# Random-feature attention with normalisation, then context-conditioned linear and FP6-quantised layers

A Trainium2 kernel in raw Bass, and a series of changes to it. Each change is traced through the code, then its result is given.

The function attention walks a fixed list of steps per batch on the tensor, scalar and vector engines, while sync loads inputs and stores normalised rows to normed, and gpsimd splits x into high and low parts and computes the norm's powers. The function context_and_quantised then takes 32 pairs of 128-row tiles through a ring of eight xs slots: sync loads a pair, the tensor engine transposes and multiplies, vector and gpsimd quantise, and scalar normalises in place. Both functions run a first body, a loop and a tail, so that work of one trip overlaps the next. Inside these main blocks cross-engine order is set by explicit semaphore counts, and context_and_quantised has one x_loaded and one stored semaphore per ring slot.

## The inputs

The reference program's inputs, by name, type and shape:

~~~text
x: float32 [8, 1024, 512]
ctx_2048: float32 [8, 64, 1024]
mask_BxS2_if0: int32 [8, 64]
L0_attn_proj_mat: float32 [32, 128]
L0_attn_Wq: float32 [512, 512]
L0_attn_bq: float32 [512]
L0_attn_Wk: float32 [512, 512]
L0_attn_bk: float32 [512]
L0_attn_Wv: float32 [512, 512]
L0_attn_bv: float32 [512]
L0_attn_Wo: float32 [512, 512]
L0_attn_bo: float32 [512]
L0_xattn_W_in: float32 [512, 512]
L0_xattn_b_in: float32 [512]
L0_xattn_g_res: float32 [512]
L0_xattn_g_init: float32 [1024]
L0_ffn_weight: float32 [512, 512]
L0_ffn_bias: float32 [512]
~~~

## The kernel

This version passes the check below. Parts that the changes do not touch are left out, as marked.

~~~python
from contextlib import ExitStack
import numpy as np
import concourse.bass as bass
from concourse import mybir
from concourse.alu_op_type import AluOpType as ALU
F32 = mybir.dt.float32
F32R = mybir.dt.float32r
BF16 = mybir.dt.bfloat16
I32 = mybir.dt.int32
ACT = mybir.ActivationFunctionType
AX_X = mybir.AxisListType.X
P = 128
BATCH, SEQ, D = 8, 1024, 512
HEADS, DH, MAP = 16, 32, 128
PATCHES, DCTX = 64, 1024
KD = D // P
CHUNK = 512
TPC = CHUNK // P
CHUNKS = SEQ // CHUNK
HPG = P // DH
GROUPS = HEADS // HPG
UNIT = 1024
HALF = UNIT // HPG
KUNITS = CHUNKS * GROUPS * 2
UNITS = 2 * KUNITS
ROW = D + 1
RMS_COL = D
LN_EPS = 1e-5
RMS_EPS = 1e-5
ROUND = 12582912.0
TWO_PI = float(np.nextafter(np.float32(2 * np.pi), np.float32(0)))
HALF_PI = float(np.float32(np.pi / 2))
TURNS = 1.0 / (2 * np.pi * np.sqrt(DH))
BLOCK = 32
FP6_MAX = 7.5
SCALE_MIN = 1e-30
NBLK = D // BLOCK
FP6_ROUND = 1.5 * 2.0 ** 20
EXPONENT = 0x7F800000
MAGNITUDE = 0x7FFFFFFF
class Order:
# ... lines 42 to 54 left out
    def at(self, i, mode, step, back=0):
        return i * self.n + self.place(mode, step, back)
    def ring(self, mode, step, depth):
        assert self.n % depth == 0 and self.left % depth == 0
        return self.place(mode, step) % depth
def wait(eng, sem, value):
    if isinstance(value, int) and value <= 0:
        return
    eng.wait_ge(sem, value)
def attention_steps():
    K = lambda c, g: ("k", c, g)
    Q = lambda c, g: ("q", c, g)
    V = lambda c, t: ("v", c, t)
    W = lambda c, t: ("wo", c, t)
    kv = lambda u: ("kv", u)
    out = lambda u: ("out", u)
    after = {
        0: [V(0, 1), V(0, 2)], 1: [K(0, 1), V(0, 3)], 2: [kv(0), W(1, 0)], 3: [K(0, 2), kv(1), W(1, 1)],
        4: [kv(2), W(1, 2)], 5: [K(0, 3), kv(3), W(1, 3)], 6: [kv(4), ("stats", 1)], 7: [K(1, 0), kv(5)],
        8: [kv(6), V(1, 0), V(1, 1), ("norm", 1)], 9: [K(1, 1), kv(7), V(1, 2), V(1, 3)], 10: [kv(8)],
        11: [K(1, 2), kv(9)], 12: [kv(10)], 13: [K(1, 3), kv(11)], 14: [kv(12)], 15: [Q(0, 0), kv(13)],
        16: [kv(14)], 17: [kv(15), ("kvsave",), Q(0, 1)], 18: [("kvt", 0), ("kvt", 1), out(16)],
        19: [Q(0, 2), out(17)], 20: [out(18)], 21: [Q(0, 3), out(19)], 22: [out(20)], 23: [Q(1, 0), out(21)],
        24: [out(22)], 25: [Q(1, 1), out(23)], 26: [W(0, 0), W(0, 1)],
        27: [Q(1, 2), W(0, 2), W(0, 3), out(24)], 28: [out(25), out(26), ("stats", 0)],
        29: [Q(1, 3), out(27)], 30: [out(28), ("norm", 0)], 31: [out(29)],
    }
    steps = [("last_features",), K(0, 0), out(30), V(0, 0), out(31)]
    for s in range(UNITS):
        steps += [("phase", s)] + after[s] + [("fold", s)]
    left = {("last_features",), out(30), out(31), ("stats", 1), ("norm", 1)} | {W(1, t) for t in range(TPC)}
    return steps, left
def attention(nc, x, xT, WqT, bq, WkT, bk, WvT, bv, WoT, bo, proj, eye, normed):
    steps, left = attention_steps()
    GEMM = ("k", "q", "v", "wo", "out", "kvt")
# ... lines 90 to 93 left out
    with ctx:
        sb = lambda name, shape, dt=F32: ctx.enter_context(nc.sbuf_tensor(name, shape, dt))
        ps = lambda name, shape: ctx.enter_context(nc.psum_tensor(name, shape, F32))
        sem = lambda name: ctx.enter_context(nc.semaphore(name))
# ... lines 98 to 100 left out
        proj_lo = sb("proj_lo", [P, 2, MAP], F32R)
        bias = {"k": sb("bk_col", [P, GROUPS]), "q": sb("bq_col", [P, GROUPS])}
        bv_all = sb("bv_all", [P, D])
        bo_all = sb("bo_all", [P, D])
        ident = sb("ident", [P, P])
        half_power = sb("half_power", [P, 2, TPC])
        eps = sb("eps", [P, 2, TPC])
        zero = sb("zero", [P, 1])
        with ExitStack() as pre:
            stage = {m: pre.enter_context(nc.sbuf_tensor(f"w{m}_stage", [P, KD, D], F32)) for m in "kvqo"}
            pstage = pre.enter_context(nc.sbuf_tensor("proj_stage", [P, 2, MAP], F32))
            psem = lambda name: pre.enter_context(nc.semaphore(name))
            w_in = {m: psem(f"w{m}_in") for m in "kvqo"}
            const_in, zeroed, proj_in, scaled = psem("const_in"), psem("zeroed"), psem("proj_in"), psem("scaled")
            hi_done, lo_done = psem("w_hi_done"), psem("w_lo_done")
            block = pre.enter_context(nc.Block())
            @block.sync
            def _(sp):
                for m, w in zip("kvqo", (WkT, WvT, WqT, WoT)):
                    sp.dma_start(stage[m][:], w.rearrange("(k p) o -> p k o", p=P)).then_inc(w_in[m], 16)
                sp.wait_ge(zeroed, 1)
                for r in range(HPG):
                    sp.dma_start(pstage[DH * r:DH * r + DH, r % 2, :], proj).then_inc(proj_in, 16)
            @block.scalar
            def _(act):
                act.dma_start(bias["k"][:], bk).then_inc(const_in, 16)
                act.dma_start(bias["q"][:], bq).then_inc(const_in, 16)
                act.dma_start(bv_all[:], bv.rearrange("(a n) -> a n", a=1).to_broadcast([P, D])).then_inc(const_in, 16)
                act.dma_start(bo_all[:], bo.rearrange("(a n) -> a n", a=1).to_broadcast([P, D])).then_inc(const_in, 16)
                act.dma_start(ident[:], eye).then_inc(const_in, 16)
                act.wait_ge(const_in, 16 * 5)
            @block.vector
            def _(dve):
                dve.memset(pstage[:], 0.0).then_inc(zeroed, 1)
                dve.memset(half_power[:, 0, :], -0.5)
                dve.memset(half_power[:, 1, :], 0.5)
                dve.memset(eps[:, 0, :], LN_EPS)
                dve.memset(eps[:, 1, :], RMS_EPS)
                dve.memset(zero[:], 0.0)
                for n, m in enumerate("kvqo"):
                    dve.wait_ge(w_in[m], 16)
                    dve.tensor_copy(whi[m][:], stage[m][:]).then_inc(hi_done, 1)
                    dve.wait_ge(hi_done, n + 1)
                    dve.tensor_tensor(wlo[m][:], stage[m][:], whi[m][:].bitcast(F32), ALU.subtract)
                dve.wait_ge(proj_in, 16 * HPG)
                dve.tensor_scalar(pstage[:], pstage[:], TURNS, None, ALU.mult).then_inc(scaled, 1)
                dve.wait_ge(scaled, 1)
                dve.tensor_copy(proj_hi[:], pstage[:]).then_inc(hi_done, 1)
                dve.wait_ge(hi_done, 5)
                dve.tensor_tensor(proj_lo[:], pstage[:], proj_hi[:].bitcast(F32), ALU.subtract).then_inc(lo_done, 1)
# ... lines 151 to 159 left out
        kv_cols = sb("kv_cols", [P, 2, D])
        att_hi = sb("att_hi", [P, GROUPS, CHUNK], F32R)
        att_lo = sb("att_lo", [P, GROUPS, CHUNK], F32R)
        res = sb("res", [P, TPC, ROW])
        stats = sb("stats", [P, TPC, 6])
        moments = sb("moments", [P, TPC, 2])
        counted = sb("counted", [P, 1])
        ln = sb("ln", [P, 6, TPC])
        phases = ps("phases", [P, 2, UNIT])
        kv_sum = ps("kv_sum", [P, GROUPS, 2 * MAP])
        bank = [ps(f"bank{r}", [P, D]) for r in range(2)]
        xt_loaded, x_loaded, stored = sem("xt_loaded"), sem("x_loaded"), sem("stored")
        split_hi, x_split = sem("split_hi"), sem("x_split")
# ... lines 173 to 182 left out
        LAST = BATCH
        def runs(mode, step):
            return (step in left) if mode == "tail" else (mode == "loop" or step not in left)
        block = ctx.enter_context(nc.Block())
        @block.sync
        def _(sp):
            def load_xt(k):
                wait(sp, x_split, k)
                sp.dma_start(xt_raw[:], xT_v[k]).then_inc(xt_loaded, 16)
            def load_x(k):
                wait(sp, stored, 16 * k)
                sp.dma_start(res[:, :, 0:D], x_v[k]).then_inc(x_loaded, 16)
            def store(k):
                sp.wait_ge(normed_ready, k + 1)
                sp.dma_start(normed_v[k], res[:]).then_inc(stored, 16)
            def batch(i, mode):
                if mode == "tail":
                    store(2 * i - 1)
                    sp.wait_ge(stored, 16 * 2 * LAST)
                    return
                if mode == "first":
                    load_xt(0)
                load_xt(2 * i + 1)
                if mode != "first":
                    store(2 * i - 1)
                load_x(2 * i)
                if mode != "last":
                    load_xt(2 * i + 2)
                store(2 * i)
                load_x(2 * i + 1)
            batch(0, "first")
            with sp.Fori(1, LAST - 1) as i:
                batch(i, "loop")
            batch(LAST - 1, "last")
            batch(LAST, "tail")
        @block.gpsimd
        def _(pool):
            def split(i, c, mode):
                k = 2 * i + c
                pool.wait_ge(xt_loaded, 16 * (k + 1))
                if mode != "first":
                    pool.wait_ge(product_done, order.at(i, mode, ("q", c, GROUPS - 1), back=1) + 1)
                for n in range(KD):
                    last = pool.tensor_tensor(xt_hi[c][:, n, :], xt_raw[:, n, :], zero[:].to_broadcast([P, CHUNK]), ALU.add)
                last.then_inc(split_hi, 1)
                pool.wait_ge(split_hi, k + 1)
                for n in range(KD):
                    last = pool.tensor_tensor(xt_lo[c][:, n, :], xt_raw[:, n, :], xt_hi[c][:, n, :].bitcast(F32), ALU.subtract)
                last.then_inc(x_split, 1)
            def add_bias(k):
                pool.wait_ge(x_loaded, 16 * (k + 1))
                for t in range(TPC):
                    last = pool.tensor_tensor(res[:, t, 0:D], res[:, t, 0:D], bo_all[:], ALU.add)
                last.then_inc(x_biased, 1)
            LN_STEPS = 7
            def powers(k):
                var = moments[:, :, 1]
                shifted, rstd, vr, square, inv, scale = (ln[:, n, :] for n in range(6))
                base = k * LN_STEPS
                def step(n, instruction):
                    instruction.then_inc(ln_step, 1)
                    pool.wait_ge(ln_step, base + n)
                pool.wait_ge(moments_done, k + 1)
                step(1, pool.tensor_tensor(shifted, var, eps[:, 0, :], ALU.add))
                step(2, pool.tensor_tensor(rstd, shifted, half_power[:, 0, :], ALU.pow))
                step(3, pool.tensor_tensor(vr, var, rstd, ALU.mult))
                step(4, pool.tensor_tensor(square, vr, rstd, ALU.mult))
                step(5, pool.tensor_tensor(shifted, square, eps[:, 1, :], ALU.add))
                step(6, pool.tensor_tensor(inv, shifted, half_power[:, 0, :], ALU.pow))
                step(7, pool.tensor_tensor(scale, rstd, inv, ALU.mult))
                pool.tensor_tensor(res[:, :, RMS_COL:RMS_COL + 1].rearrange("p t o -> p (t o)"), shifted,
                                   half_power[:, 1, :], ALU.pow).then_inc(ln_ready, 1)
            def batch(i, mode):
                if mode == "tail":
                    powers(2 * i - 1)
                    return
                if mode == "first":
                    split(i, 0, mode)
                split(i, 1, mode)
                if mode != "first":
                    powers(2 * i - 1)
                add_bias(2 * i)
                if mode != "last":
                    split(i + 1, 0, "loop")
                powers(2 * i)
                add_bias(2 * i + 1)
            batch(0, "first")
            with pool.Fori(1, LAST - 1) as i:
                batch(i, "loop")
            batch(LAST - 1, "last")
            batch(LAST, "tail")
        @block.tensor
        def _(pe):
# ... lines 276 to 281 left out
            def batch(i, mode):
                def freed(*places):
                    wait(pe, bank_free, i * order.n + max(places) + 1)
                for s in steps:
                    if not runs(mode, s):
# ... lines 287 to 305 left out
                    elif kind == "phase":
                        u = s[1]
                        U = UNITS * i + u
# ... lines 309 to 372 left out
        def _(act):
            def features(i, mode, u):
                U = UNITS * i + u
# ... lines 376 to 387 left out
            def batch(i, mode):
                for s in steps:
# ... lines 390 to 394 left out
                    elif kind == "phase":
                        u = s[1]
                        U = UNITS * i + u
# ... lines 398 to 425 left out
        def _(dve):
            def batch(i, mode):
                for s in steps:
# ... lines 429 to 439 left out
                    elif kind == "fold":
                        u = s[1]
                        U = UNITS * i + u
# ... lines 443 to 456 left out
                    elif kind == "v":
                        _, c, t = s
                        dve.wait_ge(product_done, n + 1)
                        if mode != "first":
                            dve.wait_ge(feat_used, KUNITS * (i - 1) + 8 * c + 8)
                        dve.tensor_tensor(v[c][:, t, :], b[:], bv_all[:], ALU.add).then_inc(bank_free, 1)
                    elif kind == "kvsave":
                        dve.wait_ge(feat_used, KUNITS * i + KUNITS)
                        dve.tensor_scalar(kv_rows[:], kv_sum[:], 1.0 / MAP, None, ALU.mult).then_inc(kv_saved, 1)
                    elif kind == "kvt":
                        dve.wait_ge(product_done, n + 1)
# ... lines 468 to 482 left out
                    elif kind == "stats":
                        k = 2 * i if s not in left else 2 * i - 1
                        dve.wait_ge(bank_free, order.at(i, mode, ("wo", s[1], TPC - 1)) + 1)
                        for t in range(TPC):
                            last = dve.bn_stats(stats[:, t, :], res[:, t, 0:D])
                        last.then_inc(stats_done, 1)
                        dve.wait_ge(stats_done, k + 1)
                        dve.tensor_scalar(counted[:], stats[:, 0, 0:1], 1.0, None, ALU.mult)
                        for t in range(TPC):
                            last = dve.bn_aggr(moments[:, t, :], stats[:, t, :])
                        last.then_inc(moments_done, 1)
                    elif kind == "norm":
                        k = 2 * i if s not in left else 2 * i - 1
                        dve.wait_ge(ln_ready, k + 1)
# ... lines 497 to 504 left out
PAIR = 2
TILES = range(PAIR)
PAIRS = BATCH * SEQ // (PAIR * P)
PPB = SEQ // (PAIR * P)
BODY_BATCHES = 2
BODY = BODY_BATCHES * PPB
BODIES = PAIRS // BODY
LIN, QUANT, BACK, FFN = 1, 2, 3, 4
RING = BODY
def slot_steps(s):
    new_batch = s % PPB == 0
    steps = [("select", s)] * new_batch
    steps += [("lin", s - LIN, t) for t in TILES]
    steps += [("turn", s, t) for t in TILES]
    steps += [("patch", s), ("count", s), ("choose", s), ("table", s)] * new_batch
# ... lines 520 to 525 left out
def context_and_quantised(nc, normed, ctx_in, lens, WinT, b_in, g_res, g_init, Wf, bf, eye, triangle, decay, places, out):
    slots = [slot_steps(s) for s in range(BODY)]
    GEMM = ("lin", "turn", "ffn", "back")
# ... lines 529 to 533 left out
    with ctx:
        sb = lambda name, shape, dt=F32: ctx.enter_context(nc.sbuf_tensor(name, shape, dt))
        ps = lambda name, shape: ctx.enter_context(nc.psum_tensor(name, shape, F32))
        sem = lambda name: ctx.enter_context(nc.semaphore(name))
# ... lines 538 to 551 left out
        with ExitStack() as pre:
            pt = lambda name, shape, dt=F32: pre.enter_context(nc.sbuf_tensor(name, shape, dt))
            psem = lambda name: pre.enter_context(nc.semaphore(name))
# ... lines 555 to 567 left out
            def _(sp):
                sp.dma_start(wf_stage[:], Wf.rearrange("(k p) i -> p k i", p=P)).then_inc(wf_in, 16)
                sp.dma_start(win_stage[:], WinT.rearrange("(k p) o -> p k o", p=P)).then_inc(win_in, 16)
                sp.dma_start(g_res_col[:], g_res).then_inc(win_in, 16)
            @block.scalar
            def _(act):
                loads = [(ident[:], eye), (triangle_sb[:], triangle), (lens_i[:], lens), (b_in_all[:], row(b_in, D, P)),
                         (bf_all[:], row(bf, D, P)), (g_init_all[:], row(g_init, D, PATCHES)), (decay_sb[:], decay),
                         (places_sb[:], row(places, SEQ, PATCHES))]
                loads += [(patch_of_row[h * PATCHES:(h + 1) * PATCHES, :], places[0:PATCHES].rearrange("(p a) -> p a", a=1))
                          for h in range(P // PATCHES)]
                for to, of in loads:
                    act.dma_start(to, of).then_inc(const_in, 16)
                act.wait_ge(const_in, 16 * len(loads))
                for k in range(KD):
                    act.wait_ge(turned, k + 1)
                    last = act.activation(wf_hi[:, k, :], bank[k][:], ACT.Identity)
                    last.then_inc(hi_done, 1)
            CONSTS = 16 * 10
            @block.vector
            def _(dve):
                done = [0]
                def chain(instruction):
                    done[0] += 1
                    instruction.then_inc(own, 1)
                    dve.wait_ge(own, done[0])
                dve.memset(ones[:], 1.0)
                dve.memset(minus_half[:], -0.5)
                dve.memset(moments[:], 1.0)
                dve.wait_ge(wf_in, 16)
                flat = lambda a: a[:].rearrange("p k i -> p (k i)")
                blocks = lambda a: flat(a).rearrange("p (b j) -> p b j", j=BLOCK)
                wide = lambda a: a[:].unsqueeze(2).to_broadcast([P, KD * NBLK, BLOCK])
                chain(dve.tensor_reduce(wscale[:], blocks(wf_stage), AX_X, ALU.max, apply_absolute_value=True))
                chain(dve.tensor_scalar(wscale[:], wscale[:], 1.0 / FP6_MAX, SCALE_MIN, ALU.mult, ALU.max))
                chain(dve.reciprocal(winv[:], wscale[:]))
                chain(dve.tensor_tensor(blocks(wf_stage), blocks(wf_stage), wide(winv), ALU.mult))
                chain(dve.tensor_scalar(flat(wround).bitcast(I32), flat(wf_stage).bitcast(I32), EXPONENT, None, ALU.bitwise_and))
                chain(dve.tensor_scalar(flat(wround), flat(wround), 1.0, FP6_ROUND, ALU.max, ALU.mult))
                chain(dve.tensor_tensor(flat(wq), flat(wf_stage), flat(wround), ALU.add))
                chain(dve.tensor_tensor(flat(wq), flat(wq), flat(wround), ALU.subtract))
                chain(dve.tensor_tensor(flat(wtie), flat(wq), flat(wf_stage), ALU.subtract))
                chain(dve.scalar_tensor_tensor(flat(wtie), flat(wround), 2.0 ** -4 / FP6_ROUND, flat(wtie), ALU.mult, ALU.is_equal))
                chain(dve.scalar_tensor_tensor(flat(wtie), flat(wround), 2.0 ** -3 / FP6_ROUND, flat(wtie), ALU.mult, ALU.mult))
                chain(dve.tensor_tensor(flat(wq), flat(wq), flat(wtie), ALU.subtract))
                dve.tensor_tensor(blocks(wq), blocks(wq), wide(wscale), ALU.mult).then_inc(wf_ready, 1)
                dve.wait_ge(win_in, 32)
                for k in range(KD):
                    last = dve.tensor_scalar(win_stage[:, k, :], win_stage[:, k, :], g_res_col[:, k:k + 1], None, ALU.mult)
                chain(last)
                chain(dve.tensor_copy(win_hi[:], win_stage[:]))
                dve.tensor_tensor(win_lo[:], win_stage[:], win_hi[:].bitcast(F32), ALU.subtract)
                dve.wait_ge(const_in, CONSTS)
                dve.tensor_copy(lens_f[:], lens_i[:]).then_inc(lens_ready, 1)
                dve.wait_ge(ends_summed, 1)
                chain(dve.tensor_scalar(ends[:], counts[0:PATCHES, 0:BATCH], -1.0, None, ALU.add))
                chain(dve.tensor_scalar(wrapped[:], ends[:], 0.0, float(SEQ), ALU.is_lt, ALU.mult))
                chain(dve.tensor_tensor(ends[:], ends[:], wrapped[:], ALU.add))
                for k in range(KD):
                    dve.wait_ge(hi_done, k + 1)
                    dve.tensor_tensor(wf_lo[:, k, :], bank[k][:], wf_hi[:, k, :].bitcast(F32), ALU.subtract)
            @block.tensor
            def _(pe):
                pe.wait_ge(const_in, CONSTS)
                pe.wait_ge(wf_ready, 1)
                for k in range(KD):
                    for o in range(KD):
                        last = pe.transpose(bank[k][:, o * P:(o + 1) * P], wq[:, o, k * P:(k + 1) * P], ident[:])
                    last.then_inc(turned, 1)
                pe.wait_ge(lens_ready, 1)
                pe.matmul(counts[0:PATCHES, 0:BATCH], triangle_sb[:], lens_f[:], start=True, stop=True).then_inc(ends_summed, 1)
# ... lines 639 to 644 left out
        grid = sb("grid", [P, PAIR * D])
        quantised = sb("quantised", [P, PAIR * D])
        scale = sb("scale", [P, PAIR * NBLK])
        inv = sb("inv", [P, PAIR * NBLK])
        stats = sb("stats2", [P, 2 * PAIR, 6])
        shifted = sb("shifted", [P, 2 * PAIR])
        ready_stats = sb("ready_stats", [P, 1])
        rstd = sb("rstd", [P, 2 * PAIR])
        shift = sb("shift", [P, 2 * PAIR])
        at_end = sb("at_end", [PATCHES, SEQ], BF16)
        is_end = sb("is_end", [P, SEQ])
        ended = sb("ended", [P, SEQ])
        chosen = [sb(f"chosen{b}", [P, SEQ], F32R) for b in range(BODY_BATCHES)]
        context = sb("context", [PATCHES, DCTX])
        squares = sb("squares", [PATCHES, DCTX])
        square_sum, mean_square, ctx_inv = sb("square_sum", [PATCHES, 1]), sb("mean_square", [PATCHES, 1]), sb("ctx_inv", [PATCHES, 1])
        patch = sb("patch", [PATCHES, D])
        table = sb("table", [P, D])
        table_parts = [sb(f"table_parts{b}", [P, D], F32R) for b in range(BODY_BATCHES)]
        x_loaded = [sem(f"x2_loaded{r}") for r in range(RING)]
        stored = [sem(f"stored2_{r}") for r in range(RING)]
        context_in = sem("context_in")
        product_done, bank_free, hi_ready = sem("product2_done"), sem("bank2_free"), sem("hi2_ready")
        at_end_ready, summed, mean_square_ready, ctx_inv_ready = sem("at_end_ready"), sem("square_summed"), sem("mean_square_ready"), sem("ctx_inv_ready")
        patch_ready, counted, counts_read, ended_ready, clipped = sem("patch_ready"), sem("counted"), sem("counts_read"), sem("ended_ready"), sem("clipped")
        chosen_ready, table_done, table_read, table_hi, table_ready = sem("chosen_ready"), sem("table_done"), sem("table_read"), sem("table_hi"), sem("table_ready")
        peak_ready, scale_known, scale_ready, y_ready = sem("peak_ready"), sem("scale_known"), sem("scale_ready"), sem("y_ready")
        exponent_ready, grid_ready, rounded, q_ready, d_ready = sem("exponent_ready"), sem("grid_ready"), sem("rounded2"), sem("q_ready"), sem("d_ready")
# ... lines 673 to 676 left out
        def runs(mode, step):
            return step[1] < 0 if mode == "tail" else (mode == "loop" or step[1] >= 0)
# ... lines 679 to 682 left out
        def slots_of(mode):
            return enumerate(slots[:FFN] if mode == "tail" else slots)
        block = ctx.enter_context(nc.Block())
        @block.sync
        def _(sp):
            def body(i, mode):
                for s, _ in slots_of(mode):
                    if mode != "tail":
                        if s % PPB == 0:
                            b = BODY_BATCHES * i + s // PPB
                            wait(sp, patch_ready, b)
                            sp.dma_start(context[:], ctx_in[b]).then_inc(context_in, 16)
                        if mode != "first":
                            sp.wait_ge(stored[s % RING], 16 * i)
                        sp.dma_start(xs[s % RING][:], normed_v[BODY * i + s]).then_inc(x_loaded[s % RING], 16)
                    if mode != "first" or s >= FFN:
                        k = BODY * i + s - FFN
                        sp.wait_ge(normed3, PAIR * (k + 1))
                        sp.dma_start(out_v[k], xs[(s - FFN) % RING][:, :, 0:D]).then_inc(stored[(s - FFN) % RING], 16)
                if mode == "tail":
                    for r in range(RING):
                        sp.wait_ge(stored[r], 16 * BODIES)
            body(0, "first")
            with sp.Fori(1, BODIES) as i:
                body(i, "loop")
            body(BODIES, "tail")
        @block.gpsimd
        def _(pool):
            wide = lambda a: a[:].unsqueeze(2).to_broadcast([P, PAIR * NBLK, BLOCK])
            blocks = lambda a: a[:].rearrange("p (b j) -> p b j", j=BLOCK)
            def body(i, mode):
                for s, steps in slots_of(mode):
                    for step in steps:
                        kind, k = step[0], step[1]
                        pair = BODY * i + k
                        if kind == "select" and mode != "tail":
                            pool.wait_ge(mean_square_ready, BODY_BATCHES * i + k // PPB + 1)
                            pool.tensor_tensor(ctx_inv[:], mean_square[:], minus_half[0:PATCHES, 0:1], ALU.pow).then_inc(ctx_inv_ready, 1)
                        elif kind == "scale" and runs(mode, step):
                            pool.wait_ge(scale_ready, pair + 1)
                            if mode != "first" or k >= 2:
                                pool.wait_ge(product_done, i * order.n + place(mode, ("back", k - 2, PAIR - 1)) + 1)
                            for t in TILES:
                                rows = scaled[k % 2][:, t * D:(t + 1) * D].rearrange("p (b j) -> p b j", j=BLOCK)
                                of = xs[k % RING][:, t, 0:D].rearrange("p (b j) -> p b j", j=BLOCK)
                                by = inv[:, t * NBLK:(t + 1) * NBLK].unsqueeze(2).to_broadcast([P, NBLK, BLOCK])
                                last = pool.tensor_tensor(rows, of, by, ALU.mult)
                            last.then_inc(y_ready, 1)
                        elif kind == "norms":
                            pool.wait_ge(shifted_ready, BODY * i + s + 1)
                            pool.tensor_tensor(rstd[:], shifted[:], minus_half[:], ALU.pow).then_inc(rstd_ready, 1)
                        elif kind == "quant" and runs(mode, step):
                            pool.wait_ge(q_ready, pair + 1)
                            pool.tensor_tensor(blocks(scaled[k % 2]), blocks(quantised), wide(scale), ALU.mult).then_inc(d_ready, 1)
                            for t in TILES:
                                last = pool.tensor_tensor(xs[k % RING][:, t, 0:D], xs[k % RING][:, t, 0:D], bf_all[:], ALU.add)
                            last.then_inc(biased, 1)
            body(0, "first")
            with pool.Fori(1, BODIES) as i:
                body(i, "loop")
            body(BODIES, "tail")
        @block.tensor
        def _(pe):
            def product(o, hi, lo, w_hi, w_lo, closed):
                for n in range(KD):
                    cols = slice(n * P, n * P + P)
                    pe.matmul(o, hi[:, cols], w_hi[:, n, :], start=(n == 0), stop=False)
                    pe.matmul(o, hi[:, cols], w_lo[:, n, :], start=False, stop=False)
                    last = pe.matmul(o, lo[:, cols], w_hi[:, n, :], start=False, stop=(closed and n == KD - 1))
                return last
            def body(i, mode):
                def freed(*places):
                    wait(pe, bank_free, i * order.n + max(places) + 1)
                for step in (x for _, steps in slots_of(mode) for x in steps if runs(mode, x)):
                    kind, k = step[0], step[1]
                    if kind in GEMM:
                        n, t = order.place(mode, step), step[2]
                        b = bank[order.ring(mode, step, len(bank))]
                        last_use = n - len(bank)
                    batch = BODY_BATCHES * i + k // PPB
                    bb = (k // PPB) % BODY_BATCHES
                    if kind == "turn":
                        pe.wait_ge(x_loaded[k % RING], 16 * (i + 1))
                        freed(last_use)
                        for m in range(KD):
                            last = pe.transpose(b[:, m * P:(m + 1) * P], xs[k % RING][:, t, m * P:(m + 1) * P], ident[:])
                        last.then_inc(product_done, 1)
                    elif kind == "lin":
                        freed(last_use, place(mode, ("turn", k, t)))
                        product(b[:], turn_hi[t], turn_lo[t], win_hi, win_lo, False)
                        if k % PPB == 0 and t == 0:
                            pe.wait_ge(chosen_ready, batch + 1)
                            pe.wait_ge(table_ready, batch + 1)
                        col = ((k % PPB) * PAIR + t) * P
                        pe.matmul(b[:], chosen[bb][:, col:col + P], table_parts[bb][:], start=False, stop=True).then_inc(product_done, 1)
                    elif kind == "count":
                        pe.wait_ge(at_end_ready, batch + 1)
                        wait(pe, counts_read, batch)
                        for h in range(SEQ // D):
                            last = pe.matmul(counts[:, h * D:(h + 1) * D], ones[:], at_end[:, h * D:(h + 1) * D], start=True, stop=True)
                        last.then_inc(counted, 1)
                    elif kind == "table":
                        pe.wait_ge(patch_ready, batch + 1)
                        wait(pe, table_read, batch)
                        pe.matmul(table_sum[:], decay_sb[:], patch[:], start=True, stop=True).then_inc(table_done, 1)
                    elif kind == "back":
                        pe.wait_ge(d_ready, BODY * i + k + 1)
                        freed(last_use)
                        for m in range(KD):
                            at = t * D + m * P
                            last = pe.transpose(b[:, m * P:(m + 1) * P], scaled[k % 2][:, at:at + P], ident[:])
                        last.then_inc(product_done, 1)
                    elif kind == "ffn":
                        freed(last_use, place(mode, ("back", k, t)))
                        product(b[:], back_hi[t], back_lo[t], wf_hi, wf_lo, True).then_inc(product_done, 1)
            body(0, "first")
            with pe.Fori(1, BODIES) as i:
                body(i, "loop")
            body(BODIES, "tail")
        @block.scalar
        def _(act):
            def body(i, mode):
                for s, steps in slots_of(mode):
                    for step in steps:
                        if not runs(mode, step):
                            continue
                        kind, k = step[0], step[1]
                        if kind in ("turn", "back"):
                            t = step[2]
                            act.wait_ge(product_done, order.at(i, mode, step) + 1)
                            to = (turn_hi if kind == "turn" else back_hi)[t]
                            act.activation(to[:], bank[order.ring(mode, step, len(bank))][:], ACT.Identity).then_inc(hi_ready, 1)
                    act.wait_ge(shift_ready, BODY * i + s + 1)
                    for kind, lag, ready, first in (("lin", LIN, normed2, 0), ("ffn", FFN, normed3, PAIR)):
                        if not runs(mode, (kind, s - lag)):
                            continue
                        for t in TILES:
                            n = first + t
                            rows = xs[(s - lag) % RING][:, t, 0:D]
                            act.activation(rows, rows, ACT.Identity, scale=rstd[:, n:n + 1], bias=shift[:, n:n + 1]).then_inc(ready, 1)
            body(0, "first")
            with act.Fori(1, BODIES) as i:
                body(i, "loop")
            body(BODIES, "tail")
        @block.vector
        def _(dve):
            def body(i, mode):
                for s, steps in slots_of(mode):
                    slot = BODY * i + s
                    for step in steps:
                        kind, k = step[0], step[1]
# ... lines 834 to 843 left out
                        if kind == "select":
                            dve.tensor_scalar(at_end[:], places_sb[:], ends[:, bass.ds(batch, 1)], None, ALU.is_equal).then_inc(at_end_ready, 1)
                            dve.wait_ge(context_in, 16 * (batch + 1))
                            dve.scalar_tensor_tensor(squares[:], context[:], 1.0, context[:], ALU.mult, ALU.mult,
                                                     accum_out=square_sum[:]).then_inc(summed, 1)
                            dve.wait_ge(summed, batch + 1)
                            dve.tensor_scalar(mean_square[:], square_sum[:], 1.0 / DCTX, RMS_EPS, ALU.mult, ALU.add).then_inc(mean_square_ready, 1)
                        elif kind == "lin":
                            rows = xs[k % RING]
                            dve.wait_ge(product_done, n + 1)
                            dve.scalar_tensor_tensor(rows[:, t, 0:D], rows[:, t, 0:D], rows[:, t, RMS_COL:RMS_COL + 1], b[:],
                                                     ALU.mult, ALU.add).then_inc(bank_free, 1)
                        elif kind in ("turn", "back"):
                            hi, lo = (turn_hi, turn_lo) if kind == "turn" else (back_hi, back_lo)
                            dve.wait_ge(hi_ready, hi_order.at(i, mode, step) + 1)
                            dve.tensor_tensor(lo[t][:], b[:], hi[t][:].bitcast(F32), ALU.subtract).then_inc(bank_free, 1)
                        elif kind == "patch":
                            dve.wait_ge(ctx_inv_ready, batch + 1)
                            dve.scalar_tensor_tensor(patch[:], context[:, 0:D], ctx_inv[:], g_init_all[:], ALU.mult, ALU.mult).then_inc(patch_ready, 1)
                        elif kind == "count":
                            dve.wait_ge(counted, batch + 1)
# ... lines 865 to 872 left out
                        elif kind == "table":
                            dve.wait_ge(table_done, batch + 1)
                            dve.tensor_tensor(table[:], table_sum[:], b_in_all[:], ALU.add).then_inc(table_read, 1)
                            dve.wait_ge(table_read, batch + 1)
                            dve.tensor_copy(table_parts[bb][:], table[:]).then_inc(table_hi, 1)
# ... lines 878 to 880 left out
                        elif kind == "scale":
                            dve.wait_ge(normed2, PAIR * (pair + 1))
                            wait(dve, d_ready, pair)
                            dve.tensor_reduce(scale[:], xs[k % RING][:, :, 0:D].rearrange("p l (b j) -> p l b j", j=BLOCK), AX_X, ALU.max,
                                              apply_absolute_value=True).then_inc(peak_ready, 1)
                            dve.wait_ge(peak_ready, pair + 1)
                            dve.tensor_scalar(scale[:], scale[:], 1.0 / FP6_MAX, SCALE_MIN, ALU.mult, ALU.max).then_inc(scale_known, 1)
                            dve.wait_ge(scale_known, pair + 1)
                            dve.reciprocal(inv[:], scale[:]).then_inc(scale_ready, 1)
                        elif kind == "ffn":
                            dve.wait_ge(product_done, n + 1)
                            dve.wait_ge(biased, pair + 1)
                            dve.tensor_tensor(xs[k % RING][:, t, 0:D], b[:], xs[k % RING][:, t, 0:D], ALU.add).then_inc(bank_free, 1)
                        elif kind == "norms":
                            have = [(what, lag, first) for what, lag, first in (("lin", LIN, 0), ("ffn", FFN, PAIR))
                                    if runs(mode, (what, s - lag))]
                            for what, lag, _ in have[-1:]:
                                dve.wait_ge(bank_free, order.at(i, mode, (what, s - lag, PAIR - 1)) + 1)
                            for what, lag, first in have:
                                for t in TILES:
                                    dve.bn_stats(stats[:, first + t, :], xs[(s - lag) % RING][:, t, 0:D]).then_inc(stats_done, 1)
                            done = STATS[mode](i, s)
                            wait(dve, stats_done, done)
                            if have:
                                dve.tensor_scalar(ready_stats[:], stats[:, have[0][2], 0:1], 1.0, None, ALU.mult)
                            for what, lag, first in have:
                                for t in TILES:
                                    dve.bn_aggr(moments[:, first + t, :], stats[:, first + t, :]).then_inc(moments_done, 1)
                            wait(dve, moments_done, done)
                            if mode == "loop" or mode == "tail" or s - FFN >= 1:
                                dve.wait_ge(normed3, PAIR * (slot - FFN))
                            if mode != "tail" and (mode == "loop" or s >= 2):
                                dve.wait_ge(normed2, PAIR * (slot - LIN))
                            dve.tensor_scalar(shifted[:], moments[:, :, 1], LN_EPS, None, ALU.add).then_inc(shifted_ready, 1)
                        elif kind == "shift":
                            dve.wait_ge(rstd_ready, slot + 1)
                            dve.scalar_tensor_tensor(shift[:], moments[:, :, 0], -1.0, rstd[:], ALU.mult, ALU.mult).then_inc(shift_ready, 1)
                        elif kind == "quant":
                            y = scaled[k % 2]
                            dve.wait_ge(y_ready, pair + 1)
                            dve.tensor_scalar(grid[:].bitcast(I32), y[:].bitcast(I32), EXPONENT, None, ALU.bitwise_and).then_inc(exponent_ready, 1)
                            dve.wait_ge(exponent_ready, pair + 1)
                            dve.tensor_scalar(grid[:], grid[:], 1.0, FP6_ROUND, ALU.max, ALU.mult).then_inc(grid_ready, 1)
                            dve.wait_ge(grid_ready, pair + 1)
                            dve.tensor_tensor(quantised[:], y[:], grid[:], ALU.add).then_inc(rounded, 1)
                            dve.wait_ge(rounded, pair + 1)
                            dve.tensor_tensor(quantised[:], quantised[:], grid[:], ALU.subtract).then_inc(q_ready, 1)
            STATS = {
# ... lines 929 to 954 left out
def program(nc, t, out):
    normed = nc.dram_tensor("normed", (BATCH * SEQ, ROW), F32, kind="Internal").ap()
# ... lines 957 to 960 left out
def kernel(**inputs):
# ... lines 962 to 965 left out
    tensors = {n: nc.dram_tensor(n, a.shape, mybir.dt.from_np(a.dtype), kind="ExternalInput").ap() for n, a in arrays.items()}
    out = nc.dram_tensor("out", (BATCH, SEQ, D), F32, kind="ExternalOutput").ap()
# ... lines 968 to 970 left out
~~~

## The check

Each version is built for the chip and then run in the instruction-level simulator with its race detector on. The run must end, and the outputs must be finite and agree with the reference within bounds. A version can fail by a data race (a PSUM bank conflict among them), a semaphore race, a deadlock, NaN or inf, wrong values, a read of memory that it has not written, or a refusal by the build. The simulator fills memory that was never written with NaN and refuses most reads of bytes that still belong to an earlier tile.

## Change 1, to the kernel above

~~~diff
--- before.py
+++ after.py
@@ -104,8 +104,6 @@
         bo_all = sb("bo_all", [P, D])
         ident = sb("ident", [P, P])
         half_power = sb("half_power", [P, 2, TPC])
-        eps = sb("eps", [P, 2, TPC])
-        zero = sb("zero", [P, 1])
         with ExitStack() as pre:
             stage = {m: pre.enter_context(nc.sbuf_tensor(f"w{m}_stage", [P, KD, D], F32)) for m in "kvqo"}
             pstage = pre.enter_context(nc.sbuf_tensor("proj_stage", [P, 2, MAP], F32))
@@ -134,9 +132,6 @@
                 dve.memset(pstage[:], 0.0).then_inc(zeroed, 1)
                 dve.memset(half_power[:, 0, :], -0.5)
                 dve.memset(half_power[:, 1, :], 0.5)
-                dve.memset(eps[:, 0, :], LN_EPS)
-                dve.memset(eps[:, 1, :], RMS_EPS)
-                dve.memset(zero[:], 0.0)
                 for n, m in enumerate("kvqo"):
                     dve.wait_ge(w_in[m], 16)
                     dve.tensor_copy(whi[m][:], stage[m][:]).then_inc(hi_done, 1)
@@ -163,7 +158,6 @@
         res = sb("res", [P, TPC, ROW])
         stats = sb("stats", [P, TPC, 6])
         moments = sb("moments", [P, TPC, 2])
-        counted = sb("counted", [P, 1])
         ln = sb("ln", [P, 6, TPC])
         phases = ps("phases", [P, 2, UNIT])
         kv_sum = ps("kv_sum", [P, GROUPS, 2 * MAP])
@@ -223,7 +217,7 @@
                 if mode != "first":
                     pool.wait_ge(product_done, order.at(i, mode, ("q", c, GROUPS - 1), back=1) + 1)
                 for n in range(KD):
-                    last = pool.tensor_tensor(xt_hi[c][:, n, :], xt_raw[:, n, :], zero[:].to_broadcast([P, CHUNK]), ALU.add)
+                    last = pool.tensor_copy(xt_hi[c][:, n, :], xt_raw[:, n, :])
                 last.then_inc(split_hi, 1)
                 pool.wait_ge(split_hi, k + 1)
                 for n in range(KD):
@@ -243,11 +237,11 @@
                     instruction.then_inc(ln_step, 1)
                     pool.wait_ge(ln_step, base + n)
                 pool.wait_ge(moments_done, k + 1)
-                step(1, pool.tensor_tensor(shifted, var, eps[:, 0, :], ALU.add))
+                step(1, pool.tensor_scalar(shifted, var, LN_EPS, None, ALU.add))
                 step(2, pool.tensor_tensor(rstd, shifted, half_power[:, 0, :], ALU.pow))
                 step(3, pool.tensor_tensor(vr, var, rstd, ALU.mult))
                 step(4, pool.tensor_tensor(square, vr, rstd, ALU.mult))
-                step(5, pool.tensor_tensor(shifted, square, eps[:, 1, :], ALU.add))
+                step(5, pool.tensor_scalar(shifted, square, RMS_EPS, None, ALU.add))
                 step(6, pool.tensor_tensor(inv, shifted, half_power[:, 0, :], ALU.pow))
                 step(7, pool.tensor_tensor(scale, rstd, inv, ALU.mult))
                 pool.tensor_tensor(res[:, :, RMS_COL:RMS_COL + 1].rearrange("p t o -> p (t o)"), shifted,
@@ -487,7 +481,6 @@
                             last = dve.bn_stats(stats[:, t, :], res[:, t, 0:D])
                         last.then_inc(stats_done, 1)
                         dve.wait_ge(stats_done, k + 1)
-                        dve.tensor_scalar(counted[:], stats[:, 0, 0:1], 1.0, None, ALU.mult)
                         for t in range(TPC):
                             last = dve.bn_aggr(moments[:, t, :], stats[:, t, :])
                         last.then_inc(moments_done, 1)
@@ -510,7 +503,7 @@
 BODY = BODY_BATCHES * PPB
 BODIES = PAIRS // BODY
 LIN, QUANT, BACK, FFN = 1, 2, 3, 4
-RING = BODY
+RING = 8
 def slot_steps(s):
     new_batch = s % PPB == 0
     steps = [("select", s)] * new_batch
@@ -648,7 +641,6 @@
         inv = sb("inv", [P, PAIR * NBLK])
         stats = sb("stats2", [P, 2 * PAIR, 6])
         shifted = sb("shifted", [P, 2 * PAIR])
-        ready_stats = sb("ready_stats", [P, 1])
         rstd = sb("rstd", [P, 2 * PAIR])
         shift = sb("shift", [P, 2 * PAIR])
         at_end = sb("at_end", [PATCHES, SEQ], BF16)
@@ -901,8 +893,6 @@
                                     dve.bn_stats(stats[:, first + t, :], xs[(s - lag) % RING][:, t, 0:D]).then_inc(stats_done, 1)
                             done = STATS[mode](i, s)
                             wait(dve, stats_done, done)
-                            if have:
-                                dve.tensor_scalar(ready_stats[:], stats[:, have[0][2], 0:1], 1.0, None, ALU.mult)
                             for what, lag, first in have:
                                 for t in TILES:
                                     dve.bn_aggr(moments[:, first + t, :], stats[:, first + t, :]).then_inc(moments_done, 1)
~~~

The change drops eps, zero, counted and ready_stats with the instructions that used them, turns three gpsimd tensor_tensor forms into tensor_copy or tensor_scalar, and writes RING as 8. Two things are to be checked: whether the stats_done waits alone order the bn_stats writes of stats before bn_aggr reads them, and whether tensor_copy leaves in xt_hi the rounded value that the xt_lo subtraction needs.

In attention four `bn_stats` fill stats, and the last carries `.then_inc(stats_done, 1)`; VectorE's queue is a strict FIFO. `dve.wait_ge(stats_done, k + 1)` stands before the first `bn_aggr`. In the second function every `bn_stats` raises stats_done, and `wait(dve, stats_done, done)` keeps its place and count. The removed instructions stood after those waits and wrote only counted and ready_stats, whose allocations go with them. A wait on the producer's completion is enough for a read after a write on VectorE, so `bn_aggr` reads finished statistics.

Adding 0.0 and copying hand the same fp32 value, up to the sign of a zero, to the same output xt_hi, so the conversion to its element type is unchanged. The subtraction follows `pool.wait_ge(split_hi, k + 1)` and reads the stored bits through `.bitcast(F32)`, so xt_lo is the remainder of exactly what xt_hi holds.

The immediates `LN_EPS` and `RMS_EPS` are the values that filled eps, and both instructions still raise ln_step. `RING = 8` equals BODY, 2 * 4.

Verdict: it passes the check.

Result: the version passed the check.

## Change 2, on top of change 1

~~~diff
--- before.py
+++ after.py
@@ -653,9 +653,7 @@
         patch = sb("patch", [PATCHES, D])
         table = sb("table", [P, D])
         table_parts = [sb(f"table_parts{b}", [P, D], F32R) for b in range(BODY_BATCHES)]
-        x_loaded = [sem(f"x2_loaded{r}") for r in range(RING)]
-        stored = [sem(f"stored2_{r}") for r in range(RING)]
-        context_in = sem("context_in")
+        x_loaded, stored, context_in = sem("x2_loaded"), sem("stored2"), sem("context_in")
         product_done, bank_free, hi_ready = sem("product2_done"), sem("bank2_free"), sem("hi2_ready")
         at_end_ready, summed, mean_square_ready, ctx_inv_ready = sem("at_end_ready"), sem("square_summed"), sem("mean_square_ready"), sem("ctx_inv_ready")
         patch_ready, counted, counts_read, ended_ready, clipped = sem("patch_ready"), sem("counted"), sem("counts_read"), sem("ended_ready"), sem("clipped")
@@ -685,15 +683,14 @@
                             wait(sp, patch_ready, b)
                             sp.dma_start(context[:], ctx_in[b]).then_inc(context_in, 16)
                         if mode != "first":
-                            sp.wait_ge(stored[s % RING], 16 * i)
-                        sp.dma_start(xs[s % RING][:], normed_v[BODY * i + s]).then_inc(x_loaded[s % RING], 16)
+                            sp.wait_ge(stored, 16 * (BODY * i + s - RING + 1))
+                        sp.dma_start(xs[s % RING][:], normed_v[BODY * i + s]).then_inc(x_loaded, 16)
                     if mode != "first" or s >= FFN:
                         k = BODY * i + s - FFN
                         sp.wait_ge(normed3, PAIR * (k + 1))
-                        sp.dma_start(out_v[k], xs[(s - FFN) % RING][:, :, 0:D]).then_inc(stored[(s - FFN) % RING], 16)
+                        sp.dma_start(out_v[k], xs[(s - FFN) % RING][:, :, 0:D]).then_inc(stored, 16)
                 if mode == "tail":
-                    for r in range(RING):
-                        sp.wait_ge(stored[r], 16 * BODIES)
+                    sp.wait_ge(stored, 16 * PAIRS)
             body(0, "first")
             with sp.Fori(1, BODIES) as i:
                 body(i, "loop")
@@ -754,7 +751,7 @@
                     batch = BODY_BATCHES * i + k // PPB
                     bb = (k // PPB) % BODY_BATCHES
                     if kind == "turn":
-                        pe.wait_ge(x_loaded[k % RING], 16 * (i + 1))
+                        pe.wait_ge(x_loaded, 16 * (BODY * i + k + 1))
                         freed(last_use)
                         for m in range(KD):
                             last = pe.transpose(b[:, m * P:(m + 1) * P], xs[k % RING][:, t, m * P:(m + 1) * P], ident[:])
~~~

The change replaces the per-slot semaphores x_loaded and stored with one semaphore each, waited on at running totals over all pairs. Two things are to be checked: whether x_loaded at 16 * (BODY * i + k + 1) proves that this pair's load into xs has landed, and whether stored at 16 * (BODY * i + s - RING + 1) proves that the store out of xs[s % RING] has finished.

In the first body sync issues the loads of pairs 0, 1, 2 and 3 with no wait on any of them; before pair 4 it stops at `wait(sp, patch_ready, b)` with b = 1. All four loads raise the one x_loaded, 16 each, 64 in all. The tensor engine's first turn waits `pe.wait_ge(x_loaded, 16 * (BODY * i + k + 1))`, which is 16. The Trainium skill, "DMA: Bandwidth & Descriptors", states that each DMA engine adds its own 1 as its share lands, and that two DMAs in flight on one semaphore can fill each other's count. Four engines finishing early in each load give 16 while most of pair 0 is missing. The transpose then reads xs[0] unloaded: a semaphore race, and harmful on a chip.

Before the load at i = 1, s = 0, pairs 0 to 3 have stores issued, and `sp.wait_ge(stored, 16 * (BODY * i + s - RING + 1))` asks for 16 of their 64. No store is issued until pair 0 has passed its turns, so x_loaded breaks before any wait on stored.

Verdict: it fails with a semaphore race.

Result: the version failed with a semaphore race.

~~~text
SemaphoreRace: PE (I-5069) waits for semaphore $141 x2_loaded >= 16, which can be met by SP (I-4633) (incremented it to 16) and also by SP (I-4636) (incremented it to 64): on hardware the wait may pass after either.
~~~

## Change 3, to the kernel above

~~~diff
--- before.py
+++ after.py
@@ -69,17 +69,17 @@
     kv = lambda u: ("kv", u)
     out = lambda u: ("out", u)
     after = {
-        0: [V(0, 1), V(0, 2)], 1: [K(0, 1), V(0, 3)], 2: [kv(0), W(1, 0)], 3: [K(0, 2), kv(1), W(1, 1)],
-        4: [kv(2), W(1, 2)], 5: [K(0, 3), kv(3), W(1, 3)], 6: [kv(4), ("stats", 1)], 7: [K(1, 0), kv(5)],
-        8: [kv(6), V(1, 0), V(1, 1), ("norm", 1)], 9: [K(1, 1), kv(7), V(1, 2), V(1, 3)], 10: [kv(8)],
-        11: [K(1, 2), kv(9)], 12: [kv(10)], 13: [K(1, 3), kv(11)], 14: [kv(12)], 15: [Q(0, 0), kv(13)],
-        16: [kv(14)], 17: [kv(15), ("kvsave",), Q(0, 1)], 18: [("kvt", 0), ("kvt", 1), out(16)],
-        19: [Q(0, 2), out(17)], 20: [out(18)], 21: [Q(0, 3), out(19)], 22: [out(20)], 23: [Q(1, 0), out(21)],
-        24: [out(22)], 25: [Q(1, 1), out(23)], 26: [W(0, 0), W(0, 1)],
-        27: [Q(1, 2), W(0, 2), W(0, 3), out(24)], 28: [out(25), out(26), ("stats", 0)],
-        29: [Q(1, 3), out(27)], 30: [out(28), ("norm", 0)], 31: [out(29)],
+        0: [K(0, 1), V(0, 2)], 1: [V(0, 3)], 2: [K(0, 2), kv(0)], 3: [kv(1), W(1, 0)],
+        4: [K(0, 3), kv(2)], 5: [kv(3), W(1, 1)], 6: [K(1, 0), kv(4)], 7: [kv(5), V(1, 0), V(1, 1)],
+        8: [K(1, 1), kv(6), V(1, 2)], 9: [kv(7), V(1, 3)], 10: [K(1, 2), kv(8)],
+        11: [kv(9), W(1, 2)], 12: [K(1, 3), kv(10)], 13: [kv(11), W(1, 3), ("stats", 1)], 14: [Q(0, 0), kv(12)], 15: [kv(13)],
+        16: [Q(0, 1), kv(14), ("norm", 1)], 17: [kv(15), ("kvsave",)], 18: [Q(0, 2), ("kvt", 0), ("kvt", 1), out(16)],
+        19: [out(17)], 20: [Q(0, 3), out(18)], 21: [out(19)], 22: [Q(1, 0), out(20)], 23: [out(21)],
+        24: [Q(1, 1), out(22)], 25: [out(23)], 26: [Q(1, 2), W(0, 0), W(0, 1)],
+        27: [W(0, 2), W(0, 3), out(24)], 28: [Q(1, 3), out(25), out(26), ("stats", 0)],
+        29: [out(27)], 30: [out(28), ("norm", 0)], 31: [out(29)],
     }
-    steps = [("last_features",), K(0, 0), out(30), V(0, 0), out(31)]
+    steps = [("last_features",), K(0, 0), out(30), V(0, 0), out(31), V(0, 1)]
     for s in range(UNITS):
         steps += [("phase", s)] + after[s] + [("fold", s)]
     left = {("last_features",), out(30), out(31), ("stats", 1), ("norm", 1)} | {W(1, t) for t in range(TPC)}
@@ -687,25 +687,16 @@
         def _(sp):
             def body(i, mode):
                 for s, _ in slots_of(mode):
-                    if mode != "tail":
-                        if s % PPB == 0:
-                            b = BODY_BATCHES * i + s // PPB
-                            wait(sp, patch_ready, b)
-                            sp.dma_start(context[:], ctx_in[b]).then_inc(context_in, 16)
-                        if mode != "first":
-                            sp.wait_ge(stored[s % RING], 16 * i)
-                        sp.dma_start(xs[s % RING][:], normed_v[BODY * i + s]).then_inc(x_loaded[s % RING], 16)
-                    if mode != "first" or s >= FFN:
-                        k = BODY * i + s - FFN
-                        sp.wait_ge(normed3, PAIR * (k + 1))
-                        sp.dma_start(out_v[k], xs[(s - FFN) % RING][:, :, 0:D]).then_inc(stored[(s - FFN) % RING], 16)
-                if mode == "tail":
-                    for r in range(RING):
-                        sp.wait_ge(stored[r], 16 * BODIES)
+                    if s % PPB == 0:
+                        b = BODY_BATCHES * i + s // PPB
+                        wait(sp, patch_ready, b)
+                        sp.dma_start(context[:], ctx_in[b]).then_inc(context_in, 16)
+                    if mode != "first":
+                        sp.wait_ge(stored[s % RING], 16 * i)
+                    sp.dma_start(xs[s % RING][:], normed_v[BODY * i + s]).then_inc(x_loaded[s % RING], 16)
             body(0, "first")
             with sp.Fori(1, BODIES) as i:
                 body(i, "loop")
-            body(BODIES, "tail")
         @block.gpsimd
         def _(pool):
             wide = lambda a: a[:].unsqueeze(2).to_broadcast([P, PAIR * NBLK, BLOCK])
@@ -801,8 +792,14 @@
             body(BODIES, "tail")
         @block.scalar
         def _(act):
+            def store(i, k):
+                pair = BODY * i + k
+                act.wait_ge(normed3, PAIR * (pair + 1))
+                act.dma_start(out_v[pair], xs[k % RING][:, :, 0:D]).then_inc(stored[k % RING], 16)
             def body(i, mode):
                 for s, steps in slots_of(mode):
+                    if mode != "first" or s > FFN:
+                        store(i, s - FFN - 1)
                     for step in steps:
                         if not runs(mode, step):
                             continue
~~~

The change reorders the attention steps in after, moves the out_v stores from the sync queue to a function store on the scalar queue, and removes sync's tail. Two things are to be checked: whether store runs once for every pair from 0 to PAIRS - 1, and whether the new order keeps every K, Q, V and W step ahead of the steps that need its result.

`store(i, s - FFN - 1)` runs in the first body for s = 5 to 7, pairs 0 to 2. The loop, i = 1 to 3, gives pairs 8i - 5 to 8i + 2, so 3 to 26, and the tail's four slots give 27 to 30. Pair 31 has no store, so its 256 rows of out are never written and would hold NaN.

KUNITS is 16, two units per (c, g): phase 2 needs `K(0, 1)`, listed under 0, and each later K and Q also stands two entries ahead. `V(0, 3)` under 1 precedes `kv(0)` under 2, `V(1, 3)` under 9 precedes `kv(8)` under 10, and `W(1, 3)` precedes `("stats", 1)` under 13. The order holds.

The end decides. stored[0] to stored[6] each receive four stores, 64. The waits left, `sp.wait_ge(stored[s % RING], 16 * i)`, stop at 48; those for `16 * BODIES` went with sync's tail. The program ends with seven final increments that no engine waited for, a semaphore race, met before outputs are compared.

Verdict: it fails with a semaphore race.

Result: the version failed with a semaphore race.

~~~text
SemaphoreRace: The program ends on core 0 but no engine of the core is ordered after these semaphore increments. Wait for each on core 0 before the program ends (a plain Pool drain also waits for Pool's own DMAs):
  semaphore $149 stored2_0: Activation (I-6676) (incremented it to 64)
  semaphore $150 stored2_1: Activation (I-6707) (incremented it to 64)
  semaphore $151 stored2_2: Activation (I-6738) (incremented it to 64)
  semaphore $152 stored2_3: Activation (I-6765) (incremented it to 64)
  semaphore $153 stored2_4: Activation (I-6776) (incremented it to 64)
  semaphore $154 stored2_5: Activation (I-6785) (incremented it to 64)
  semaphore $155 stored2_6: Activation (I-6794) (incremented it to 64)
~~~

## Change 4, to the kernel above

~~~diff
--- before.py
+++ after.py
@@ -69,17 +69,17 @@
     kv = lambda u: ("kv", u)
     out = lambda u: ("out", u)
     after = {
-        0: [V(0, 1), V(0, 2)], 1: [K(0, 1), V(0, 3)], 2: [kv(0), W(1, 0)], 3: [K(0, 2), kv(1), W(1, 1)],
-        4: [kv(2), W(1, 2)], 5: [K(0, 3), kv(3), W(1, 3)], 6: [kv(4), ("stats", 1)], 7: [K(1, 0), kv(5)],
-        8: [kv(6), V(1, 0), V(1, 1), ("norm", 1)], 9: [K(1, 1), kv(7), V(1, 2), V(1, 3)], 10: [kv(8)],
-        11: [K(1, 2), kv(9)], 12: [kv(10)], 13: [K(1, 3), kv(11)], 14: [kv(12)], 15: [Q(0, 0), kv(13)],
-        16: [kv(14)], 17: [kv(15), ("kvsave",), Q(0, 1)], 18: [("kvt", 0), ("kvt", 1), out(16)],
-        19: [Q(0, 2), out(17)], 20: [out(18)], 21: [Q(0, 3), out(19)], 22: [out(20)], 23: [Q(1, 0), out(21)],
-        24: [out(22)], 25: [Q(1, 1), out(23)], 26: [W(0, 0), W(0, 1)],
-        27: [Q(1, 2), W(0, 2), W(0, 3), out(24)], 28: [out(25), out(26), ("stats", 0)],
-        29: [Q(1, 3), out(27)], 30: [out(28), ("norm", 0)], 31: [out(29)],
+        0: [K(0, 1), V(0, 2)], 1: [V(0, 3)], 2: [K(0, 2), kv(0)], 3: [kv(1), W(1, 0)],
+        4: [K(0, 3), kv(2)], 5: [kv(3), W(1, 1)], 6: [K(1, 0), kv(4)], 7: [kv(5), V(1, 0), V(1, 1)],
+        8: [K(1, 1), kv(6), V(1, 2)], 9: [kv(7), V(1, 3)], 10: [K(1, 2), kv(8)],
+        11: [kv(9), W(1, 2)], 12: [K(1, 3), kv(10)], 13: [kv(11), W(1, 3), ("stats", 1)], 14: [Q(0, 0), kv(12)], 15: [kv(13)],
+        16: [Q(0, 1), kv(14), ("norm", 1)], 17: [kv(15), ("kvsave",)], 18: [Q(0, 2), ("kvt", 0), ("kvt", 1), out(16)],
+        19: [out(17)], 20: [Q(0, 3), out(18)], 21: [out(19)], 22: [Q(1, 0), out(20)], 23: [out(21)],
+        24: [Q(1, 1), out(22)], 25: [out(23)], 26: [Q(1, 2), W(0, 0), W(0, 1)],
+        27: [W(0, 2), W(0, 3), out(24)], 28: [Q(1, 3), out(25), out(26), ("stats", 0)],
+        29: [out(27)], 30: [out(28), ("norm", 0)], 31: [out(29)],
     }
-    steps = [("last_features",), K(0, 0), out(30), V(0, 0), out(31)]
+    steps = [("last_features",), K(0, 0), out(30), V(0, 0), out(31), V(0, 1)]
     for s in range(UNITS):
         steps += [("phase", s)] + after[s] + [("fold", s)]
     left = {("last_features",), out(30), out(31), ("stats", 1), ("norm", 1)} | {W(1, t) for t in range(TPC)}
@@ -687,25 +687,16 @@
         def _(sp):
             def body(i, mode):
                 for s, _ in slots_of(mode):
-                    if mode != "tail":
-                        if s % PPB == 0:
-                            b = BODY_BATCHES * i + s // PPB
-                            wait(sp, patch_ready, b)
-                            sp.dma_start(context[:], ctx_in[b]).then_inc(context_in, 16)
-                        if mode != "first":
-                            sp.wait_ge(stored[s % RING], 16 * i)
-                        sp.dma_start(xs[s % RING][:], normed_v[BODY * i + s]).then_inc(x_loaded[s % RING], 16)
-                    if mode != "first" or s >= FFN:
-                        k = BODY * i + s - FFN
-                        sp.wait_ge(normed3, PAIR * (k + 1))
-                        sp.dma_start(out_v[k], xs[(s - FFN) % RING][:, :, 0:D]).then_inc(stored[(s - FFN) % RING], 16)
-                if mode == "tail":
-                    for r in range(RING):
-                        sp.wait_ge(stored[r], 16 * BODIES)
+                    if s % PPB == 0:
+                        b = BODY_BATCHES * i + s // PPB
+                        wait(sp, patch_ready, b)
+                        sp.dma_start(context[:], ctx_in[b]).then_inc(context_in, 16)
+                    if mode != "first":
+                        sp.wait_ge(stored[s % RING], 16 * i)
+                    sp.dma_start(xs[s % RING][:], normed_v[BODY * i + s]).then_inc(x_loaded[s % RING], 16)
             body(0, "first")
             with sp.Fori(1, BODIES) as i:
                 body(i, "loop")
-            body(BODIES, "tail")
         @block.gpsimd
         def _(pool):
             wide = lambda a: a[:].unsqueeze(2).to_broadcast([P, PAIR * NBLK, BLOCK])
@@ -801,8 +792,14 @@
             body(BODIES, "tail")
         @block.scalar
         def _(act):
+            def store(i, k):
+                pair = BODY * i + k
+                act.wait_ge(normed3, PAIR * (pair + 1))
+                act.dma_start(out_v[pair], xs[k % RING][:, :, 0:D]).then_inc(stored[k % RING], 16)
             def body(i, mode):
                 for s, steps in slots_of(mode):
+                    if mode != "first" or s > FFN:
+                        store(i, s - FFN - 1)
                     for step in steps:
                         if not runs(mode, step):
                             continue
@@ -824,6 +821,9 @@
             with act.Fori(1, BODIES) as i:
                 body(i, "loop")
             body(BODIES, "tail")
+            store(BODIES, -1)
+            for r in range(RING):
+                act.wait_ge(stored[r], 16 * BODIES)
         @block.vector
         def _(dve):
             def body(i, mode):
~~~

The change reorders the attention steps in after and moves the out_v stores and the closing stored waits from the sync queue to the scalar queue. Two things are to be checked: whether each W step reads att_hi and att_lo before later out steps overwrite them, and whether store covers every pair once, with each normed3 wait met by activations earlier in the scalar queue.

The steps out(16) to out(23) stand under 18 to 25, `W(0, 0)` to `W(0, 3)` under 26 and 27, and out(24) comes last under 27. For the other chunk, out(30) and out(31) stand at the head of the next batch, `W(1, 0)` to `W(1, 3)` under 3, 5, 11 and 13, and out(16) not until 18. K(0, 1) and each later K and Q stand two entries ahead of the phase that needs them, and V(0, 3) and V(1, 3) precede kv(0) and kv(8). Both "wo" and "out" are in GEMM, so their products run on the tensor engine in this order. The Trainium skill, "TensorE: Matmul & The Clock Gate", states that matmuls complete in program order. The results of out(24) or out(16) therefore exist only after the W products have read att_hi and att_lo.

The first body stores pairs 0 to 2, the loop 3 to 26, the tail 27 to 30, and `store(BODIES, -1)` pair 31: 32 stores, each once. The store at slot s waits for normed3 at 2(8i + s - 4), exactly the count that slot s - 1's activations reach. Each stored[r] gets four stores, 64, which `act.wait_ge(stored[r], 16 * BODIES)` awaits; each reload's `16 * i` counts one store per earlier round.

Verdict: it passes the check.

Result: the version passed the check.

## Change 5, to the kernel above

~~~diff
--- before.py
+++ after.py
@@ -705,7 +705,6 @@
             body(0, "first")
             with sp.Fori(1, BODIES) as i:
                 body(i, "loop")
-            body(BODIES, "tail")
         @block.gpsimd
         def _(pool):
             wide = lambda a: a[:].unsqueeze(2).to_broadcast([P, PAIR * NBLK, BLOCK])
~~~

The change removes the sync queue's call body(BODIES, "tail") in context_and_quantised, leaving its first body and its loop. Two things are to be checked: whether every pair from 0 to PAIRS - 1 has its store to out_v issued by the remaining calls, and whether the kernel's end is held until every store counted by stored has landed.

The first body stores pairs 0 to 3 at s = 4 to 7. The loop, i = 1 to 3, stores `k = BODY * i + s - FFN`, pairs 4 to 27. Pairs 28 to 31 belonged to the tail's four slots, so their 1024 rows of out are never written and would hold NaN.

Pair 27's store, at i = 3, s = 7, is the last thing sync issues and brings stored[3] to 64 after pairs 3, 11 and 19. The waits still reached, `sp.wait_ge(stored[s % RING], 16 * i)`, ask for at most 48; `sp.wait_ge(stored[r], 16 * BODIES)` sits under `if mode == "tail":`.

Pairs 24 to 26 are stored before the load of pair 31, which the tensor engine awaits on x_loaded[7]. The Trainium skill, "DMA: Bandwidth & Descriptors", states that a semaphore increment lands after every earlier write of its DMA engine, so that wait covers them. Nothing follows pair 27's store. The program ends with stored[3]'s last increment unordered, a semaphore race, met before the unwritten rows are compared.

Verdict: it fails with a semaphore race.

Result: the version failed with a semaphore race.

~~~text
SemaphoreRace: The program ends on core 0 but no engine of the core is ordered after these semaphore increments. Wait for each on core 0 before the program ends (a plain Pool drain also waits for Pool's own DMAs):
  semaphore $152 stored2_3: SP (I-4816) (incremented it to 64)
~~~
